# A change to a kernel

A Trainium2 kernel in Tile. Each change is traced through the code before it is run; then its result is given, and at the end why.

## The inputs

From the reference program:

~~~python
kernel_name = 'mk_conv_attn_hybrid_d2_conv_nhwc128_221a8e'
~~~

The reference program's inputs, by name, type and shape:

~~~text
x: float32 [4, 48, 48, 128]
L0_conv_in_proj_w: float32 [512, 128]
L0_conv_conv_w: float32 [256, 1, 3, 3]
L0_conv_conv_b: float32 [256]
L0_conv_x_proj_w: float32 [4, 40, 256]
L0_conv_dt_proj_w: float32 [4, 256, 8]
L0_conv_dt_proj_b: float32 [4, 256]
L0_conv_A_logs: float32 [1024, 16]
L0_conv_Ds: float32 [1024]
L0_conv_norm_g: float32 [256]
L0_conv_norm_b: float32 [256]
L0_conv_out_proj_w: float32 [128, 256]
L1_ffn_sigma: float32 [16]
L1_ffn_phi: float32 [4096, 16]
L1_ffn_M_u: float32 [4, 3, 128, 128]
L1_ffn_M_phi_plus: float32 [4, 16, 128, 128]
L1_ffn_M_phi_minus: float32 [4, 16, 128, 128]
L1_ffn_log_weights: float32 [4]
L1_ffn_gumbel: float32 [4]
~~~

## The kernel

This version passes the check below. Parts that the changes do not touch are left out, as marked.

~~~python
from contextlib import ExitStack
import concourse.bass as bass
import concourse.tile as tile
from concourse import mybir
from concourse.masks import make_identity
from concourse._compat import with_exitstack
F32 = mybir.dt.float32
AF = mybir.ActivationFunctionType
ALU = mybir.AluOpType
AX = mybir.AxisListType
PSUM = bass.MemoryType.PSUM
DRAM = bass.MemoryType.DRAM
P = 128
B, H, W, C = 4, 48, 48, 128
L = H * W
NJ = L // 256
D, NS, R, K = 256, 16, 8, 4
NH = D // P
CS = 384
SUB = 384
NT = L // P
G4, DL, C4, Q4 = 4, 32, 4, 4
KF = 16
NF = 4
LA = L // 2
# ... lines 26 to 31 stand in the diff
class Stage:
    def __init__(self, tc, name, side, **pools):
        self.es = ExitStack()
        for p, (bufs, space) in pools.items():
            setattr(self, p, self.es.enter_context(
                tc.tile_pool(name=f"{name}_{p}", bufs=bufs, side=side, space=space, reuse_waits="tile")))
    def close(self):
        self.es.close()
@with_exitstack
def hybrid_kernel(ctx: ExitStack, tc: tile.TileContext, a: dict, out: bass.AP):
    nc = tc.nc
    ctx.enter_context(tc.manual_schedule())
    wp = ctx.enter_context(tc.tile_pool(name="w", bufs=1, side="left"))
    keep = ctx.enter_context(tc.tile_pool(name="keep", bufs=1, side="left"))
    res = ctx.enter_context(tc.tile_pool(name="res", bufs=1, space=DRAM))
    dram = ctx.enter_context(tc.tile_pool(name="dram", bufs=3, space=DRAM))
    psm = ctx.enter_context(tc.tile_pool(name="psm", bufs=1, side="left", space=PSUM))
    ident = wp.tile([P, P], F32, name="ident")
    make_identity(nc, ident)
    mhalf = wp.tile([P, NT], F32, name="mhalf")
    nc.vector.memset(mhalf, -0.5)
    def load(name, shape, src):
        t = wp.tile(shape, F32, name=name)
        nc.scalar.dma_start(t, src)
        return t
    win = load("win", [P, 2 * D], a["in_proj_wT"])
    cw = load("cw", [P, NH, 9], a["conv_w"].rearrange("(h p) t -> p h t", p=P))
    cb = load("cb", [P, NH], a["conv_b"].rearrange("(h p) -> p h", p=P))
    xw = load("xw", [P, NH, K, 64], a["x_proj_wT"].rearrange("(h p) k r -> p h k r", p=P))
    dtw = load("dtw", [R + 1, K, D], a["dt_proj_wT"])
    A = load("A", [P, K, NH * G4, Q4], a["A_logs"])
    Dk = load("Dk", [P, K, NH], a["Ds"].rearrange("(k h p) -> p k h", p=P, h=NH))
    ng = load("ng", [P, NH], a["norm_g"].rearrange("(h p) -> p h", p=P))
# ... lines 65 to 70 stand in the diff
    nc.scalar.activation(A, A, AF.Exp)
    nc.vector.tensor_scalar_mul(A, A, -1.0)
    dsum = wp.tile([P, NH], F32, name="dsum")
    nc.vector.tensor_add(dsum, Dk[:, 0], Dk[:, 1])
    nc.vector.tensor_add(dsum, dsum, Dk[:, 2])
    nc.vector.tensor_add(dsum, dsum, Dk[:, 3])
    gmean = wp.tile([P, C // 4, 4], F32, name="gmean")
    nc.vector.memset(gmean, 0.25)
    nc.gpsimd.affine_select(gmean, gmean, pattern=[[-4, C // 4], [0, 4]], compare_op=ALU.is_ge,
                            fill=0.0, base=0, channel_multiplier=1)
    nc.gpsimd.affine_select(gmean, gmean, pattern=[[4, C // 4], [0, 4]], compare_op=ALU.is_ge,
                            fill=0.0, base=3, channel_multiplier=-1)
    gmean = gmean.rearrange("p g c -> p (g c)")
    dmean = wp.tile([P, P], F32, name="dmean")
# ... lines 85 to 95 left out
    csum = wp.tile([P, DL], F32, name="csum")
    nc.vector.tensor_reduce(csum, ident.rearrange("p (c j) -> p j c", j=DL), AX.X, ALU.add)
    mone = wp.tile([P, 1], F32, name="mone")
    nc.vector.memset(mone, -1.0)
    shift = wp.tile([P, 1], F32, name="shift")
    nc.vector.memset(shift, -SHIFT)
# ... lines 102 to 126 stand in the diff
        tasks = []
        st = pool.tile([P, L // SUB, 6], F32, tag="gst", name=f"gst{b}")
        g = pool.tile([P, 5], F32, tag="gg", name=f"gg{b}")
        mv = pool.tile([P, 2], F32, tag="gmv", name=f"gmv{b}")
        xT = pool.tile([P, L], F32, tag="xT", name=f"xT{b}")
        xpad = pool.tile([P, H + 2, W + 2], F32, tag="xpad", name=f"xpad{b}")
        nc.gpsimd.memset(xpad, 0.0)
        xc = xcs[b] = [keep.tile([P, H, W], F32, tag=f"xc{h}", name=f"xc{b}_{h}") for h in range(NH)]
# ... lines 135 to 149 stand in the diff
                    nc.vector.bn_aggr(mv, st)
            tasks.append((pe, rest, False))
        def mean():
            now = {}
            def pe():
                now["ps"] = mm_tile(f"gm{b}")
                nc.tensor.matmul(now["ps"][:, 0:1], gmean, mv[:, 0:1], start=True, stop=True)
            def rest():
                nc.vector.tensor_copy(g[:, 0:1], now["ps"][:, 0:1])
                nc.vector.tensor_tensor(g[:, 1:2], mv[:, 0:1], g[:, 0:1], ALU.subtract)
                nc.vector.scalar_tensor_tensor(g[:, 2:3], g[:, 1:2], g[:, 1:2], mv[:, 1:2], ALU.mult, ALU.add)
            tasks.append((pe, rest, True))
        def var():
            now = {}
            def pe():
                now["ps"] = mm_tile(f"gv{b}")
                nc.tensor.matmul(now["ps"][:, 0:1], gmean, g[:, 2:3], start=True, stop=True)
            def rest():
                nc.vector.tensor_scalar_add(g[:, 3:4], now["ps"][:, 0:1], 1e-5)
# ... lines 169 to 173 left out
        def proj(h, i, z):
            now = {}
            def pe():
                now["ps"] = mm_tile(f"ip{b}_{h}_{i}_{z}")
                nc.tensor.matmul(now["ps"][:, :SUB], win[:, z * D + h * P:z * D + (h + 1) * P], xT[:, cols(i)],
                                 start=True, stop=True)
            def rest():
                if z:
                    t = pool.tile([P, SUB], F32, tag=f"z{i % 2}", name=f"z{b}_{h}_{i}")
                    nc.scalar.copy(t, now["ps"][:, :SUB])
                    nc.sync.dma_start(zs[h, :, cols(i)], t)
# ... lines 185 to 215 stand in the diff
            nc.vector.tensor_scalar_mul(yaccs[b][h], xcs[b][h], dsum[:, h:h + 1])
    def in_order(t, k, lo, n):
        if k % 2 == 0:
            return t[:, lo // W:(lo + n) // W, :]
        return t.rearrange("p h w -> p w h")[:, lo // H:(lo + n) // H, :]
    def mm_tile(name):
        return psm.tile([P, 512], F32, tag="mm", name=name)
    class Chunk:
        def __init__(self, b, k, c):
            self.b, self.k, self.lo = b, k, c * CS
# ... lines 226 to 234 left out
        def prep(self, pool):
            k, name, xc = self.k, self.name, xcs[self.b]
            yield
            xd = self.xd = pool.xd.tile([64, CS], F32, tag="xd", name=f"xd{name}")
# ... lines 239 to 269 left out
            def load(h):
                rep = pool.rep.tile([P, 2, G4, CS], F32, tag="rep", name=f"rep{name}_{h}")
                for c in range(C4):
                    nc.sync.dma_start(rep[c * DL:(c + 1) * DL], d[h])
                self.rep.append(rep)
# ... lines 275 to 299 left out
    class Unit:
# ... lines 301 to 305 left out
            self.bt = ps.tile([P, 512], F32, tag="B", name=f"B{self.name}")
            nc.tensor.matmul(self.bt[:, :CS], spread[32:64, self.q].rearrange("p c j -> p (c j)"),
                             self.ch.xd[32:64], start=True, stop=True)
        def enter(self, pool):
            s = self.s = pool.tile([P, G4, CS], F32, tag="s", name=f"s{self.name}")
            bt = self.ch.bc[self.q] if self.pool else self.bt[:, :CS]
            eng = nc.gpsimd if self.pool else nc.vector
            eng.tensor_tensor(s, self.ch.rep[self.h][:, 1], bt.unsqueeze(1).to_broadcast([P, G4, CS]), ALU.mult)
# ... lines 314 to 321 left out
        def times_c(self):
            ch = self.ch
            if not ch.last:
                end = 0 if ch.rev else CS - 1
# ... lines 326 to 346 left out
    def begin_scans(b, pool):
        chunks = [Chunk(b, k, c) for k, c in order]
        preps = [ch.prep(pool) for ch in chunks]
        for cols in preps[0]:
            if cols is not None:
                yield
        for i in FETCHED:
            chunks[0].fetch(i, pool)
        for i in range(2 * EARLY):
# ... lines 356 to 362 stand in the diff
        def more(share):
            while done[0] < share * total:
                cols = next(work, None)
                if cols is None:
                    break
# ... lines 368 to 376 stand in the diff
                done[0] += CS
        def prepare(s):
            ci, j = divmod(s, len(quads))
            for c in [ci + 1] * (j <= TURN + 1) + [ci + 2] * (j >= TURN):
                if c < len(chunks):
                    done[0] += next(preps[c], None) or 0
        def refill(s, i):
            if 0 <= s < len(units) and s // len(quads) + 1 < len(chunks):
                u, nxt = units[s], chunks[s // len(quads) + 1]
                if u.h == NH - 1:
                    nxt.fetch(i + u.q, front)
# ... lines 388 to 392 left out
        for s in range(len(units) + 2):
# ... lines 394 to 409 left out
            if pending:
                pending.pop().add_y()
            refill(s - 3, Q4)
            if s + 1 < len(units) and units[s + 1].pool:
                refill(s + 1, 0)
            if s >= 2:
                units[s - 2].sum_c(back.psy)
                done[0] += CS
                if units[s - 2].q == Q4 - 1:
                    pending.append(units[s - 2])
            more((s + 1) / len(units))
            prepare(s)
# ... lines 422 to 507 stand in the diff
            for q, (lo, w) in enumerate(chunks):
                if i < NT:
                    p = ps.pss.tile([P, 512], F32, tag="s", name=f"s{b}_{i}_{q}")
                    nc.tensor.matmul(p[:, :w], xnT[:, i * P:(i + 1) * P], xnT[:, lo:lo + w], start=True, stop=True)
                    nc.scalar.activation(nxt[:, lo:lo + w], p[:, :w], AF.Exp, bias=shift, accum_out=sm[:, i, q:q + 1])
                if i > 0:
# ... lines 514 to 582 stand in the diff
            for t, src in zip(M, ("M_phi_plus", "M_phi_minus")):
                nc.sync.dma_start(t, a[src][:, k].rearrange("i d e -> d i e"))
            W = pool.two.tile([P, 2, NF, P], F32, tag="W", name=f"W{k}")
            for i in range(NF):
                nc.scalar.activation(W[:, 0, i], ident, AF.Copy, scale=ws[:, k, i:i + 1])
                nc.scalar.activation(W[:, 1, i], nident, AF.Copy, scale=ws[:, k, i:i + 1])
            yield 0
            for q in range(2):
                G = pool.two.tile([P, 3, 2, C], F32, tag="Gm", name=f"Gm{k}_{q}")
                for j in (1, 0):
                    p = ps.psc.tile([P, 3, C], F32, tag="c", name=f"G{k}_{q}_{j}")
                    for i in range(NF):
                        n = NF - 1 - i if j else 1
                        if i == (NF - 1 if j else 0):
                            continue
                        for t in range(2):
                            nc.tensor.matmul(p[:, :n] if j else p[:, NF - 1 - i], W[:, q if t else 0, i],
                                             M[t][:, i].unsqueeze(1).to_broadcast([P, n, C]) if j else M[t][:, i],
                                             start=(t == 0 and (i == 0 or not j)),
                                             stop=(t == 1 and (i == NF - 2 or not j)))
# ... lines 603 to 631 stand in the diff
        u, sums = us[b]
        items = [(blk, k) for blk in BLOCKS for k in range(KF)]
        tts, Gs, Q, U, now, nxt = {}, {}, {}, {}, {}, [0]
        def slots(n):
            (lo, hi, place, extra), k = items[n]
            m = min(3, SLOT // (2 * (hi + 1)))
            return [range(i, min(i + m, 3)) for i in range(0, 3, m)]
        order = [(n, cs) for n in range(len(items)) for cs in slots(n)]
        def fetch(n, c):
            held = next(i for i, (j, cs) in enumerate(order) if j == n and c in cs)
            while nxt[0] < min(held + 4, len(order)):
# ... lines 643 to 659 left out
        def conv(n, c, g):
            (lo, hi, place, extra), k = items[n]
            w = hi - lo
            first = lo - (g == 1 and c != 1)
# ... lines 664 to 668 left out
            for J in range(nb):
                at, kp = max(first, J * P) if J else first, KP[J]
                end = J * P - 1
# ... lines 672 to 682 left out
            else:
                if g == 0:
                    dst, src, q = U[n][:, c - 1::6], p[:, :2 * w], Q[g]
                elif c == 1:
                    dst, src = U[n][:, 2:6:3], p[:, :2 * w]
                    q = Q[g].rearrange("p (e m) -> p e m", e=2)[:, :, 1:]
                else:
                    dst, src, q = U[n][:, 3:5], p[:, 1:1 + 2 * w], Q[g][:, 1:1 + 2 * w]
                src, q = [x if len(x.shape) == 3 else x.rearrange("p (e m) -> p e m", e=2) for x in (src, q)]
                nc.vector.tensor_tensor(dst, src, q, ALU.add)
            yield 2 * (hi - at)
# ... lines 694 to 701 stand in the diff
            nc.sync.dma_start(now["T", n][:hi - lo], td[4 * lo:4 * hi].rearrange("(p j) c -> p j c", j=4))
        def parts(w, extra):
            return ((w, 1), (extra, 0)) if extra else ((w, 0),)
        def ar(n):
            (lo, hi, place, extra), k = items[n]
            w = hi - lo
            p = ps.psp.tile([P, 512], F32, tag="p", name=f"pr{b}_{n}")
# ... lines 709 to 715 stand in the diff
        def project(n):
            (lo, hi, place, extra), k = items[n]
            w = hi - lo
            p = now["p"].rearrange("p f r m -> p (f r) m")
            for q in range(2):
                for v, x in reversed(parts(w, extra)):
                    nc.tensor.matmul(p[:, :, :v], Gs[n][:, q, x, :], U[n][:, 4 * q:4 * q + 4, :v], start=False,
                                     stop=(k == KF - 1 and q == 1 and v == w))
                yield 4 * (w + extra)
            if k == KF - 1:
                now["o"] = pool.one.tile([P, 512], F32, tag="o", name=f"o{b}_{n}")
                nc.scalar.copy(now["o"][:, :4 * w], now["p"].rearrange("p f r m -> p (f r m)"))
        def end(n):
# ... lines 729 to 740 left out
        for n, (_, k) in enumerate(items):
            if k == 0:
                begin(n)
            for c in range(3):
                for g in range(2):
                    yield from conv(n, c, g)
                    fetch(n, c)
                    if (c, g) == (0, 1) and n > 0:
                        yield from project(n - 1)
                        fetch_G(n)
                    elif n == 0 and (c, g) == (0, 0):
                        fetch_G(0)
                    if (c, g) == (1, 1) and k == 0:
                        if n > 0:
                            yield from end(n - 1)
                        yield from ar(n)
# ... lines 757 to 836 stand in the diff
    from concourse.bass_utils import run_bass_kernel_spmd
    i = {n: np.asarray(v) for n, v in inputs.items()}
    l0, l1 = "L0_conv_", "L1_ffn_"
    xw = np.zeros((D, K, 64), np.float32)
    xp = i[l0 + "x_proj_w"].transpose(2, 0, 1)
    xw[:, :, :R] = xp[:, :, :R]
    xw[:, :, 32:] = xp[:, :, R:]
    phi = np.zeros((KF, 2, 2, LF + P + 1), np.float32)
    phi[..., :LF] = i[l1 + "phi"][:L].reshape(LF, 2, 2, KF).transpose(3, 2, 1, 0)[..., ::-1]
# ... lines 846 to 875 left out
~~~

## The check

Each version is built for the chip and then run in the instruction-level simulator with its race detector on. The run must end, and the outputs must be finite and agree with the reference within bounds. A version can fail by a data race, a semaphore race, a deadlock, NaN or inf, wrong values, a read of memory that it has not written, or a refusal by the build. The simulator fills memory that was never written with NaN and refuses most reads of bytes that still belong to an earlier tile. Tile gives a tile its slot at its first write; tiles of one tag take their slots in the order in which the code first writes them, while other ready work may be reordered; a deadlock over slots is found when the kernel is built. The race detector takes semaphore waits and drains, with what follows from them, as order. Queue order serves between TensorE's matmuls and transposes, except in the row-tile case below; on another engine it does not order a compute instruction's write after an earlier compute instruction's read, whatever the distance. It also counts as data races, when nothing orders them, two engines on one PSUM bank and 32-partition quadrant, reads included; two matmuls from different row tiles of one tiling mode into one bank and quadrant; and two Pool instructions in which different Q7 cores both read or both write the same 16 partitions, the cores being counted from each operand's start partition. A wait on an engine's compute instruction covers its earlier compute instructions. Most reads of SBUF or PSUM bytes last written under another tensor's name are refused, padding included.

## Change 1, to the kernel above

~~~diff
--- before.py
+++ after.py
@@ -26,6 +26,7 @@
 LF = LA // 2
 NM = (LF + P - 1) // P
 KP = [min(P, LF - J * P) for J in range(NM)]
+PIECES = [4, 4, 4, 4, 2]
 SLOT = 2 * (LF + 1)
 BLOCKS = [(0, 128, 0, 72), (128, 256, 2, 16), (256, 384, 4, 32), (384, 512, 5, 0), (512, 576, 5, 0)]
 SHIFT = 55.0
@@ -65,6 +66,8 @@
     nb = load("nb", [P, NH], a["norm_b"].rearrange("(h p) -> p h", p=P))
     owg = load("owg", [P, NH, C], a["out_proj_wT"].rearrange("(h p) c -> p h c", p=P))
     owb = wp.tile([P, NH, C], F32, name="owb")
+    nc.vector.tensor_scalar_mul(cw, cw, 0.5)
+    nc.vector.tensor_scalar_mul(cb, cb, 0.5)
     for h in range(NH):
         nc.vector.tensor_scalar_mul(owb[:, h], owg[:, h], nb[:, h:h + 1])
         nc.vector.tensor_scalar_mul(owg[:, h], owg[:, h], ng[:, h:h + 1])
@@ -102,25 +105,27 @@
     carry = wp.tile([P, NH, Q4, G4], F32, name="carry")
     zs = res.tile([NH, P, L], F32, name="zd")
     td = res.tile([L, C], F32, name="td")
-    ud = res.tile([P, 2 + L], F32, name="ud")
+    ud = res.tile([P, 4, 1 + LF], F32, name="ud")
     gd = res.tile([KF, P, 2, 2 * NF - 2, C], F32, name="gd")
     mud = res.tile([P, 2 * NF - 2, 3, C], F32, name="mud")
     fd = res.tile([KF, 3, 2, LF + P], F32, name="fd")
-    def tokens(x):
-        return x.rearrange("(J p f) c -> p J f c", p=P, f=2)
+    def tokens(x, J):
+        n = PIECES[J]
+        return x[512 * J:512 * J + P * n].rearrange("(p j) c -> p j c", j=n)
     def exp_ln():
         nc.scalar.preload_act_table_set("natural_log_exp_and_others")
-    def normed_block(x, d, eps, pool, name):
+    def normed(x, d, eps, small, sq, name):
         k, m = x.shape[:2]
-        s, v = [pool.tile([P, NT], F32, tag=f"ln_{n}", name=f"ln_{n}{name}")[:k, :m] for n in "sv"]
-        sq = pool.tile([P, NT // 3, C], F32, tag="ln_sq", name=f"ln_sq{name}")[:k, :m]
+        s, v = [small.tile([P, 6], F32, tag=f"ln_{n}", name=f"ln_{n}{name}")[:k, :m] for n in "sv"]
         nc.vector.tensor_reduce(s, x, AX.X, ALU.add)
         nc.vector.tensor_scalar_mul(s, s, 1.0 / C)
         nc.vector.tensor_tensor(d, x, s.unsqueeze(2).to_broadcast([k, m, C]), ALU.subtract)
-        nc.scalar.activation(sq, d, AF.Square)
-        nc.vector.tensor_reduce(v, sq, AX.X, ALU.add)
+        nc.scalar.activation(sq[:k], d, AF.Square)
+        yield
+        nc.vector.tensor_reduce(v, sq[:k], AX.X, ALU.add)
         nc.vector.tensor_scalar(v, v, 1.0 / C, eps, ALU.mult, ALU.add)
         nc.gpsimd.tensor_tensor(v, v, mhalf[:k, :m], ALU.pow)
+        yield
         nc.vector.tensor_tensor(d, d, v.unsqueeze(2).to_broadcast([k, m, C]), ALU.mult)
     xcs, yaccs, us = {}, {}, {}
     def prologue(b, pool, mm_tile):
@@ -135,15 +140,19 @@
         rows, parts = SUB // W, SUB // P
         def cols(i):
             return slice(i * SUB, (i + 1) * SUB)
+        xs = {}
+        def load_x(i):
+            if i < L // SUB:
+                xs[i] = pool.tile([P, parts, C], F32, tag=f"tok{i % 4}", name=f"x{b}_{i}")
+                nc.sync.dma_start(xs[i], a["x"][b, cols(i)].rearrange("(i p) c -> p i c", p=P))
         def enter(i):
             now = {}
             def pe():
-                x = pool.tile([P, parts, C], F32, tag=f"tok{i % 2}", name=f"x{b}_{i}")
-                nc.sync.dma_start(x, a["x"][b, cols(i)].rearrange("(i p) c -> p i c", p=P))
                 now["ps"] = mm_tile(f"tr{b}_{i}")
                 for t in range(parts):
-                    nc.tensor.transpose(now["ps"][:, t * P:(t + 1) * P], x[:, t], ident)
+                    nc.tensor.transpose(now["ps"][:, t * P:(t + 1) * P], xs[i][:, t], ident)
             def rest():
+                load_x(i + 4)
                 nc.vector.tensor_copy(xT[:, cols(i)], now["ps"][:, :SUB])
                 nc.vector.bn_stats(st[:, i], xT[:, cols(i)])
                 if i == L // SUB - 1:
@@ -185,31 +194,54 @@
                     return
                 nc.scalar.copy(xpad[:, 1 + i * rows:1 + (i + 1) * rows, 1:W + 1],
                                now["ps"][:, :SUB].rearrange("p (r w) -> p r w", w=W))
-                if i == L // SUB - 1:
-                    nc.vector.tensor_scalar(xc[h], xpad[:, 0:H, 0:W], cw[:, h, 0:1], cb[:, h:h + 1],
-                                            ALU.mult, ALU.add)
-                    for t in range(1, 9):
-                        dy, dx = divmod(t, 3)
-                        nc.vector.scalar_tensor_tensor(xc[h], xpad[:, dy:dy + H, dx:dx + W], cw[:, h, t:t + 1], xc[h],
-                                                       ALU.mult, ALU.add)
             tasks.append((pe, rest, not (h or i or z)))
+        def nothing():
+            pass
+        def taps(h):
+            def tap(t):
+                dy, dx = divmod(t, 3)
+                x = xpad[:, dy:dy + H, dx:dx + W]
+                if t == 0:
+                    nc.vector.tensor_scalar(xc[h], x, cw[:, h, 0:1], cb[:, h:h + 1], ALU.mult, ALU.add)
+                else:
+                    nc.vector.scalar_tensor_tensor(xc[h], x, cw[:, h, t:t + 1], xc[h], ALU.mult, ALU.add)
+            return [(nothing, lambda t=t: tap(t), t == 0) for t in range(9)]
+        def silu(h):
+            flat = xc[h].rearrange("p h w -> p (h w)")
+            ts = {}
+            def tanh(i):
+                ts[i] = pool.tile([P, 2 * SUB], F32, tag=f"th{i % 2}", name=f"th{b}_{h}_{i}")
+                nc.scalar.activation(ts[i], flat[:, 2 * i * SUB:2 * (i + 1) * SUB], AF.Tanh)
+            def times(i):
+                v = flat[:, 2 * i * SUB:2 * (i + 1) * SUB]
+                nc.vector.scalar_tensor_tensor(v, ts[i], 1.0, v, ALU.add, ALU.mult)
+            return [(lambda i=i: tanh(i), lambda i=i: times(i), i == 0) for i in range(3)]
         n = L // SUB
+        for i in range(4):
+            load_x(i)
         for i in range(n):
             enter(i)
         mean()
         var()
         for i in range(n):
             proj(0, i, 0)
+        zs_ = []
         for h in range(NH):
             for i in range(n):
                 proj(h, i, 1)
+                zs_.append(tasks.pop())
+        conv0 = taps(0)
+        for i in range(9):
+            tasks.append(conv0[i])
+            tasks.append(zs_[i])
         for i in range(n):
             proj(1, i, 0)
+            if i % 2:
+                tasks.append(zs_[9 + i // 2])
+                tasks.append(silu(0)[i // 2])
+        tasks.extend(taps(1))
+        tasks.extend(silu(1))
         return tasks
-    def activate(b):
-        for h in range(NH):
-            nc.scalar.activation(xcs[b][h], xcs[b][h], AF.Silu)
-        exp_ln()
     def start_y(b):
         yaccs[b] = [keep.tile([P, H, W], F32, tag=f"ya{h}", name=f"ya{b}_{h}") for h in range(NH)]
         for h in range(NH):
@@ -356,7 +388,7 @@
             if next(preps[1]) is not None:
                 yield
         yield chunks, preps
-    def scans(b, chunks, preps, front, back, work, work_cols):
+    def scans(b, chunks, preps, front, sp, back, work, work_cols):
         units = [Unit(ch, h, q) for ch in chunks for h, q in quads]
         total = len(chunks) * CHUNK_COLS + work_cols
         done = [0]
@@ -368,9 +400,9 @@
                 done[0] += cols
         def enter(s):
             if s + 2 < len(units) and units[s + 2].pool:
-                units[s + 2].enter(back.s)
+                units[s + 2].enter(sp.s)
             if 0 <= s + 1 < len(units) and not units[s + 1].pool:
-                units[s + 1].enter(back.s)
+                units[s + 1].enter(sp.s)
         def spread(s):
             if s < len(units) and not units[s].pool:
                 units[s].spread(back.psB)
@@ -422,86 +454,90 @@
         for u in pending:
             u.add_y()
         assert next(work, None) is None
-    def epilogue(b, T, pool, ps):
+    def epilogue(b, T, xn, xnT, tmp, pool, ps):
         yf = [t.rearrange("p h w -> p (h w)") for t in yaccs.pop(b)]
-        blocks = [(J, min(2, NJ - J)) for J in range(0, NJ, 2)]
+        zr, mu, o, sq, rd, lns, pt = {}, {}, {}, {}, {}, {}, {}
         var = ps.one.tile([P, 512], F32, tag="var", name=f"var{b}")
-        sq, zr = {}, {}
-        nc.sync.dma_start(T, tokens(a["x"][b]))
-        def center(i):
-            J, m = blocks[i]
-            at, n = slice(256 * J, 256 * (J + m)), 256 * m
-            mu = ps.two.tile([P, 512], F32, tag="mu", name=f"mu{b}_{i}")
+        def at(J):
+            return slice(512 * J, 512 * J + P * PIECES[J])
+        def load_z(J):
+            n = P * PIECES[J]
+            zr[J] = tmp.tile([P, NH, 512], F32, tag=f"zr{J}", name=f"zr{b}_{J}")
+            nc.sync.dma_start(zr[J][:, :, :n], zs[:, :, at(J)].rearrange("h p t -> p h t"))
+            nc.sync.dma_start(T[:, 4 * J:4 * J + PIECES[J]], tokens(a["x"][b], J))
+        def means(J):
+            n = P * PIECES[J]
+            mu[J] = ps.two.tile([P, 512], F32, tag="mu", name=f"mu{b}_{J}")
             for h in range(NH):
-                nc.tensor.matmul(mu[:, :n], dmean, yf[h][:, at], start=(h == 0), stop=(h == NH - 1))
-            sq[i] = pool.tile([P, NH, 512], F32, tag=f"esq{i % 2}", name=f"sq{b}_{i}")
+                nc.tensor.matmul(mu[J][:, :n], dmean, yf[h][:, at(J)], start=(h == 0), stop=(h == NH - 1))
+            nc.scalar.activation(zr[J][:, :, :n], zr[J][:, :, :n], AF.Silu)
+        def center(J):
+            n = P * PIECES[J]
+            sq[J] = tmp.tile([P, NH, 512], F32, tag=f"esq{J % 2}", name=f"sq{b}_{J}")
             for h in range(NH):
-                v = yf[h][:, at]
-                nc.vector.tensor_tensor(v, v, mu[:, :n], ALU.subtract)
-                nc.scalar.activation(sq[i][:, h, :n], v, AF.Square)
-        def variance(i):
-            J, m = blocks[i]
-            for t in range(2 * m):
+                v = yf[h][:, at(J)]
+                nc.vector.tensor_tensor(v, v, mu[J][:, :n], ALU.subtract)
+                nc.scalar.activation(sq[J][:, h, :n], v, AF.Square)
+        def gate(J):
+            n = PIECES[J]
+            for j in range(n):
                 for h in range(NH):
-                    nc.tensor.matmul(var[:, 2 * J + t:2 * J + t + 1],
-                                     sq[i][:, h, 256 * (t // 2) + t % 2:256 * (t // 2 + 1):2],
-                                     dmean[:, 0:1], start=(h == 0), stop=(h == NH - 1))
-        def gate(i):
-            J, m = blocks[i]
-            at, n = slice(256 * J, 256 * (J + m)), 256 * m
-            zr[i] = pool.tile([P, NH, 512], F32, tag=f"zr{i % 2}", name=f"zr{b}_{i}")
-            nc.sync.dma_start(zr[i][:, :, :n], zs[:, :, at].rearrange("h p t -> p h t"))
-            nc.scalar.activation(zr[i][:, :, :n], zr[i][:, :, :n], AF.Silu)
+                    nc.tensor.matmul(var[:, 4 * J + j:4 * J + j + 1], sq[J][:, h, j:P * n:n], dmean[:, 0:1],
+                                     start=(h == 0), stop=(h == NH - 1))
             for h in range(NH):
-                v = yf[h][:, at]
-                nc.vector.tensor_tensor(v, v, zr[i][:, h, :n], ALU.mult)
-        def project(i):
-            J0, m = blocks[i]
-            for J in range(J0, J0 + m):
-                o = ps.two.tile([P, 2, 2, C], F32, tag="mu", name=f"op{b}_{J}")
-                for f in range(2):
+                v = yf[h][:, at(J)]
+                nc.vector.tensor_tensor(v, v, zr[J][:, h, :P * n], ALU.mult)
+            rd[J] = tmp.tile([P, 4], F32, tag=f"rd{J}", name=f"rd{b}_{J}")[:, :n]
+            nc.vector.tensor_scalar_add(rd[J], var[:, 4 * J:4 * J + n], 1e-5)
+            nc.gpsimd.tensor_tensor(rd[J], rd[J], mhalf[:, :n], ALU.pow)
+        def project(J, j0):
+            n = PIECES[J]
+            if j0 >= n:
+                return
+            o[J, j0] = p = ps.two.tile([P, 2, 2, C], F32, tag="o", name=f"op{b}_{J}_{j0}")
+            for f in range(2):
+                for i, (x, w) in enumerate(((yf, owg), ([zr[J][:, h] for h in range(NH)], owb))):
+                    lo = 512 * J * (i == 0) + j0 + f
                     for h in range(NH):
-                        nc.tensor.matmul(o[:, 0, f], yf[h][:, 256 * J + f:256 * (J + 1):2], owg[:, h],
+                        nc.tensor.matmul(p[:, i, f], x[h][:, lo:lo + P * n - j0 - f:n], w[:, h],
                                          start=(h == 0), stop=(h == NH - 1))
-                    for h in range(NH):
-                        nc.tensor.matmul(o[:, 1, f], zr[i][:, h, 256 * (J - J0) + f:256 * (J - J0 + 1):2], owb[:, h],
-                                         start=(h == 0), stop=(h == NH - 1))
-                for f in range(2):
-                    t = T[:, J, f]
-                    nc.vector.scalar_tensor_tensor(t, o[:, 0, f], rd[:, 2 * J + f:2 * J + f + 1], t, ALU.mult, ALU.add)
-                nc.vector.tensor_tensor(T[:, J], T[:, J], o[:, 1], ALU.add)
-        n = len(blocks)
-        for i in range(n + 1):
-            if i < n:
-                center(i)
-            if i > 0:
-                variance(i - 1)
-        rd = pool.tile([P, NT], F32, tag="rd", name=f"rd{b}")
-        nc.vector.tensor_scalar_add(rd, var[:, :NT], 1e-5)
-        nc.gpsimd.tensor_tensor(rd, rd, mhalf, ALU.pow)
-        for i in range(n + 1):
-            if i < n:
-                gate(i)
-            if i > 0:
-                project(i - 1)
-        exp_ln()
-    def attention(b, T, pool, ps):
+        def add(J, j0):
+            if j0 >= PIECES[J]:
+                return
+            p = o.pop((J, j0))
+            for f in range(2):
+                t = T[:, 4 * J + j0 + f]
+                nc.vector.scalar_tensor_tensor(t, p[:, 0, f], rd[J][:, j0 + f:j0 + f + 1], t, ALU.mult, ALU.add)
+            t = T[:, 4 * J + j0:4 * J + j0 + 2]
+            nc.vector.tensor_tensor(t, t, p[:, 1], ALU.add)
+        def norm(J):
+            if J not in lns:
+                n = PIECES[J]
+                sq = pool.two.tile([P, 4, C], F32, tag="ln_sq", name=f"asq{b}_{J}")[:, :n]
+                lns[J] = normed(T[:, 4 * J:4 * J + n], xn[:, 4 * J:4 * J + n], 1e-5, pool.two, sq, f"a{b}_{J}")
+            next(lns[J], None)
+        def turned(J):
+            pt[J] = ps.two.tile([P, 512], F32, tag="tr", name=f"xtr{b}_{J}")
+            for j in range(PIECES[J]):
+                nc.tensor.transpose(pt[J][:, j * P:(j + 1) * P], xn[:, 4 * J + j], ident)
+        def kept(J):
+            nc.scalar.copy(xnT[:, at(J)], pt.pop(J)[:, :P * PIECES[J]])
+        for J in range(len(PIECES)):
+            load_z(J)
+        stages = [means, center, gate, lambda J: project(J, 0), lambda J: (project(J, 2), add(J, 0)),
+                  lambda J: add(J, 2), norm, norm, norm, turned, kept]
+        for slot in range(len(PIECES) + len(stages) - 1):
+            for s, stage in reversed(list(enumerate(stages))):
+                if 0 <= slot - s < len(PIECES):
+                    stage(slot - s)
+                    yield
+    def attention(b, xn, xnT, oT, den, pool, ps):
         chunks = [(lo, min(512, L - lo)) for lo in range(0, L, 512)]
-        xn = pool.one.tile([P, NJ, 2, C], F32, tag="xn", name=f"xn{b}")
-        xnT = pool.one.tile([P, L], F32, tag="xnT", name=f"xnT{b}")
-        for i in range(3):
-            x, d = (t.rearrange("p J f c -> p (J f) c")[:, 6 * i:6 * i + 6] for t in (T, xn))
-            normed_block(x, d, 1e-5, pool.two, f"a{b}_{i}")
-            for J in range(3 * i, 3 * i + 3):
-                p = ps.pss.tile([P, 512], F32, tag="s", name=f"xtr{b}_{J}")
-                for f in range(2):
-                    nc.tensor.transpose(p[:, f * P:(f + 1) * P], xn[:, J, f, :], ident)
-                nc.scalar.copy(xnT[:, 256 * J:256 * (J + 1)], p[:, :256])
         sm = pool.one.tile([P, NT, len(chunks)], F32, tag="sm", name=f"sm{b}")
         po = [ps.pso.tile([P, 512], F32, tag=f"o{q}", name=f"o{b}_{q}") for q in range(len(chunks))]
         def values(i, e, q):
             lo, w = chunks[q]
-            nc.tensor.matmul(po[q][:, :w], xn[:, i // 2, i % 2, :], e[:, lo:lo + w], start=(i == 0), stop=(i == NT - 1))
+            nc.tensor.matmul(po[q][:, :w], xn[:, i], e[:, lo:lo + w], start=(i == 0), stop=(i == NT - 1))
         e = None
         for i in range(NT + 1):
             nxt = pool.two.tile([P, L], F32, tag="e", name=f"e{b}_{i}") if i < NT else None
@@ -514,69 +550,72 @@
                     values(i - 1, e, q)
                 yield
             e = nxt
-        oT = pool.one.tile([P, L], F32, tag="oT", name=f"oT{b}")
         for q, (lo, w) in enumerate(chunks):
             if q % 2:
                 nc.scalar.copy(oT[:, lo:lo + w], po[q][:, :w])
             else:
                 nc.vector.tensor_copy(oT[:, lo:lo + w], po[q][:, :w])
-        den = pool.one.tile([P, NT], F32, tag="den", name=f"den{b}")
         nc.vector.tensor_reduce(den, sm, AX.X, ALU.add)
         nc.vector.reciprocal(den, den)
-        yield
-        for i in range(0, NT, 2):
-            p = ps.pss.tile([P, 512], F32, tag="s", name=f"otr{b}_{i}")
-            for f in range(2):
-                nc.tensor.transpose(p[:, f * P:(f + 1) * P], oT[:, (i + f) * P:(i + f + 1) * P], ident)
-            for f in range(2):
-                t = T[:, i // 2, f, :]
-                nc.vector.scalar_tensor_tensor(t, p[:, f * P:(f + 1) * P], den[:, i + f:i + f + 1], t, ALU.mult, ALU.add)
-            yield
     MIX_COLS = KF * 2 * 2 * (6 + 3) * C
     ws = wp.tile([P, KF, NF], F32, name="ws")
     def weights(one):
-        ph = one.tile([KF, 2, 2, LF + P + 1], F32, name="ph")
-        nc.sync.dma_start(ph, a["phi"])
-        fc = one.tile([KF, 3, 2, LF + P], F32, name="fc")
-        n = LF + P
-        nc.vector.tensor_copy(fc[:, 0], ph[:, :, 0, :n])
-        nc.vector.tensor_sub(fc[:, 1], ph[:, :, 1, 1:], ph[:, :, 0, :n])
-        nc.vector.tensor_sub(fc[:, 2], ph[:, :, 1, :n], ph[:, :, 0, :n])
-        nc.sync.dma_start(fd, fc)
-        lg, gu, hard, wts = [one.tile([P, NF], F32, name=n) for n in ("lg", "gu", "hard", "wts")]
-        nc.sync.dma_start(lg, a["log_weights"].partition_broadcast(P))
-        nc.sync.dma_start(gu, a["gumbel"].partition_broadcast(P))
+        def load(name, shape, src):
+            t = one.tile(shape, F32, name=name)
+            nc.scalar.dma_start(t, src)
+            return t
+        lg = load("lg", [P, NF], a["log_weights"].partition_broadcast(P))
+        gu = load("gu", [P, NF], a["gumbel"].partition_broadcast(P))
+        sg = load("sg", [P, KF], a["sigma"].partition_broadcast(P))
+        ph = load("ph", [KF, 2, 2, LF + P + 1], a["phi"])
+        mu = load("mu", [P, NF, 3, C], a["M_u"].rearrange("i j d e -> d i j e"))
+        for i in range(6):
+            yield
+        hard, wts = [one.tile([P, NF], F32, name=n) for n in ("hard", "wts")]
         m = one.tile([P, 2], F32, name="m")
         nc.vector.tensor_add(lg, lg, gu)
         nc.vector.tensor_reduce(m[:, 0:1], lg, AX.X, ALU.max)
         nc.vector.tensor_scalar(lg, lg, m[:, 0:1], None, ALU.subtract)
         nc.scalar.activation(lg, lg, AF.Exp)
+        yield
+        fc = one.tile([KF, 3, 2, LF + P], F32, name="fc")
+        n = LF + P
+        nc.vector.tensor_copy(fc[:, 0], ph[:, :, 0, :n])
+        yield
+        nc.vector.tensor_sub(fc[:, 1], ph[:, :, 1, 1:], ph[:, :, 0, :n])
+        yield
+        nc.vector.tensor_sub(fc[:, 2], ph[:, :, 1, :n], ph[:, :, 0, :n])
+        nc.scalar.dma_start(fd, fc)
+        yield
         nc.vector.tensor_reduce(m[:, 0:1], lg, AX.X, ALU.add)
         nc.vector.reciprocal(m[:, 0:1], m[:, 0:1])
         nc.vector.tensor_scalar_mul(lg, lg, m[:, 0:1])
         nc.vector.tensor_reduce(m[:, 0:1], lg, AX.X, ALU.max)
         nc.vector.tensor_scalar(hard, lg, m[:, 0:1], None, ALU.is_equal)
         nc.vector.memset(m[:, 1:2], 1.0)
+        yield
         for i in range(NF):
             nc.vector.tensor_tensor(hard[:, i:i + 1], hard[:, i:i + 1], m[:, 1:2], ALU.mult)
             nc.vector.tensor_tensor(m[:, 1:2], m[:, 1:2], hard[:, i:i + 1], ALU.subtract)
         nc.vector.tensor_sub(wts, hard, lg)
         nc.vector.tensor_add(wts, wts, lg)
-        sg, quarter = [one.tile([P, KF], F32, name=n) for n in ("sg", "quarter")]
-        nc.sync.dma_start(sg, a["sigma"].partition_broadcast(P))
+        yield
+        quarter = one.tile([P, KF], F32, name="quarter")
         nc.vector.memset(quarter, 0.25)
         nc.gpsimd.tensor_tensor(sg, sg, quarter, ALU.pow)
-        for i in range(NF):
-            nc.vector.tensor_scalar_mul(ws[:, :, i], sg, wts[:, i:i + 1])
-        mu = one.tile([P, NF, 3, C], F32, name="mu")
-        nc.sync.dma_start(mu, a["M_u"].rearrange("i j d e -> d i j e"))
         mum = one.tile([P, 2 * NF - 2, 3, C], F32, name="mum")
         nc.vector.tensor_scalar_mul(mum[:, 5], mu[:, 0], wts[:, 0:1])
         for i in range(1, NF):
             nc.vector.tensor_scalar_mul(mum[:, 6 - 2 * i], mu[:, i], wts[:, i:i + 1])
             if i < NF - 1:
                 nc.vector.tensor_tensor(mum[:, 5 - 2 * i], mum[:, 7 - 2 * i], mum[:, 6 - 2 * i], ALU.add)
-        nc.sync.dma_start(mud, mum)
+            yield
+        nc.scalar.dma_start(mud, mum)
+        for i in range(NF):
+            nc.vector.tensor_scalar_mul(ws[:, :, i], sg, wts[:, i:i + 1])
+        zero = one.tile([P, 4, 1], F32, name="zero")
+        nc.vector.memset(zero, 0.0)
+        nc.scalar.dma_start(ud[:, :, 0:1], zero)
     def mixture(pool, ps):
         for k in range(KF):
             M = [pool.two.tile([P, NF, C], F32, tag=f"M{j}", name=f"M{j}_{k}") for j in range(2)]
@@ -603,29 +642,54 @@
                             yield n * C
                     nc.scalar.copy(G[:, :, j], p)
                 nc.sync.dma_start(gd[k, :, q], G.rearrange("p s j c -> p (s j) c"))
-    def begin_stu(b, T, pool, ps):
+    TAIL_COLS = 1000
+    def tail(b, T, oT, den, pool, ps):
         u = keep.tile([P, NM, 4, C], F32, tag="u", name=f"u{b}")
         sums = keep.tile([P, NM, 2, C], F32, tag="us", name=f"us{b}")
         us[b] = u, sums
-        nc.sync.dma_start(tokens(td), T)
-        t = pool.one.tile([P, NM, 4, C], F32, tag="tu", name=f"tu{b}")
-        whole = L // 512
-        nc.sync.dma_start(t[:, :whole], td[:512 * whole].rearrange("(J p j) c -> p J j c", p=P, j=4))
-        nc.sync.dma_start(t[:KP[-1], whole], td[512 * whole:].rearrange("(p j) c -> p j c", j=4))
-        uT = pool.one.tile([P, 2 + L], F32, tag="uT", name=f"uT{b}")
-        nc.vector.memset(uT[:, 0:2], 0.0)
-        yield
-        for J in range(NM):
+        po, pu, lns, ts, uTs = {}, {}, {}, {}, {}
+        def turned(J):
+            po[J] = ps.psc.tile([P, 512], F32, tag="c", name=f"otr{b}_{J}")
+            for j in range(PIECES[J]):
+                i = 4 * J + j
+                nc.tensor.transpose(po[J][:, j * P:(j + 1) * P], oT[:, i * P:(i + 1) * P], ident)
+        def added(J):
+            for j in range(PIECES[J]):
+                t = T[:, 4 * J + j]
+                nc.vector.scalar_tensor_tensor(t, po[J][:, j * P:(j + 1) * P], den[:, 4 * J + j:4 * J + j + 1], t,
+                                               ALU.mult, ALU.add)
+            ts[J] = T[:, 4 * J:4 * J + 4] if J < NM - 1 else pool.one.tile([P, 4, C], F32, tag="tu", name=f"tu{b}")
+        def stored(J):
+            nc.sync.dma_start(tokens(td, J), T[:, 4 * J:4 * J + PIECES[J]])
+        def loaded(J):
+            if J == NM - 1:
+                nc.sync.dma_start(ts[J][:KP[J]], td[512 * J:].rearrange("(p j) c -> p j c", j=4))
+        def wait(J):
+            pass
+        def norm(J):
             k = KP[J]
-            normed_block(t[:k, J], u[:k, J], 1e-5, pool.two, f"u{b}_{J}")
-            nc.vector.tensor_tensor(sums[:k, J], u[:k, J, 0:2], u[:k, J, 2:4], ALU.add)
-            yield
-            p = ps.pss.tile([P, 512], F32, tag="s", name=f"utr{b}_{J}")
+            if J not in lns:
+                sq = pool.one.tile([P, 4, C], F32, tag="sq", name=f"usq{b}_{J}")
+                lns[J] = normed(ts[J][:k], u[:k, J], 1e-5, pool.two, sq, f"u{b}_{J}")
+            if next(lns[J], True):
+                nc.vector.tensor_tensor(sums[:k, J], u[:k, J, 0:2], u[:k, J, 2:4], ALU.add)
+        def uturned(J):
+            k = KP[J]
+            pu[J] = ps.psc.tile([P, 512], F32, tag="c", name=f"utr{b}_{J}")
             for j in range(4):
-                nc.tensor.transpose(p[:, j * k:(j + 1) * k], u[:k, J, j], ident[:k, :k])
-            nc.scalar.copy(uT[:, 2 + 512 * J:2 + 512 * J + 4 * k].rearrange("c (p j) -> c j p", j=4),
-                           p[:, :4 * k].rearrange("c (j p) -> c j p", j=4))
-        nc.sync.dma_start(ud, uT)
+                nc.tensor.transpose(pu[J][:, j * k:(j + 1) * k], u[:k, J, j], ident[:k, :k])
+        def kept(J):
+            uTs[J] = pool.two.tile([P, 4 * P], F32, tag="uT", name=f"uT{b}_{J}")[:, :4 * KP[J]]
+            nc.scalar.copy(uTs[J], pu.pop(J)[:, :4 * KP[J]])
+        def ustored(J):
+            nc.sync.dma_start(ud[:, :, 1 + P * J:1 + P * J + KP[J]], uTs[J].rearrange("c (j p) -> c j p", j=4))
+        stages = [turned, added, stored, loaded, wait, norm, norm, norm, uturned, kept, ustored]
+        for slot in range(NM + len(stages) - 1):
+            for s, stage in reversed(list(enumerate(stages))):
+                if 0 <= slot - s < NM:
+                    stage(slot - s)
+            yield TAIL_COLS
+    TAIL_COLS_ALL = TAIL_COLS * (NM + 10)
     STU_COLS = sum(KF * 12 * sum(hi - max(lo, J * P) for J in range((hi + P - 1) // P))
                    + (2 * KF + 3) * 4 * (hi - lo + extra) + 4 * (hi - lo) for lo, hi, place, extra in BLOCKS)
     def stu(b, pool, ps):
@@ -694,8 +758,9 @@
         def begin(n):
             (lo, hi, place, extra), k = items[n]
             m = 2 if extra else 1
-            now["x"] = pool.one.tile([P, 2 + 512], F32, tag="ux", name=f"ux{b}_{n}")
-            nc.sync.dma_start(now["x"][:, :2 + 4 * (hi - lo)], ud[:, 4 * lo:4 * hi + 2])
+            now["x"] = pool.one.tile([P, 6, P], F32, tag="ux", name=f"ux{b}_{n}")
+            nc.sync.dma_start(now["x"][:, 2:, :hi - lo], ud[:, :, 1 + lo:1 + hi])
+            nc.sync.dma_start(now["x"][:, :2, :hi - lo], ud[:, 2:, lo:hi])
             now["mu"] = pool.one.tile([P, 2, 3, C], F32, tag="mue", name=f"mue{b}_{n}")
             nc.sync.dma_start(now["mu"][:, :m], mud[:, place:place + m])
             now["T", n] = pool.two.tile([P, 4, C], F32, tag="res", name=f"res{b}_{n}")
@@ -709,7 +774,7 @@
             now["p"] = p = p[:, :4 * w].rearrange("p (f r m) -> p f r m", f=2, r=2)
             for i, (v, x) in enumerate(parts(w, extra)):
                 for j in range(3):
-                    src = now["x"][:, 2 - j:2 - j + 4 * w].rearrange("p (m r f) -> p f r m", f=2, r=2)
+                    src = now["x"][:, 2 - j:6 - j].rearrange("p (r f) m -> p f r m", f=2)
                     nc.tensor.matmul(p[:, :, :, :v], now["mu"][:, x, j, :], src[:, :, :, :v],
                                      start=(i == 0 and j == 0), stop=False)
             yield 3 * 4 * (w + extra)
@@ -757,80 +822,99 @@
         yield from project(len(items) - 1)
         yield from end(len(items) - 1)
     SB = bass.MemoryType.SB
-    def run(tasks, lag):
+    BEGIN = 25
+    def run(tasks, lag, other):
         open_ = []
         for pe, rest, after in tasks:
+            next(other, None)
             while open_ and (after or len(open_) == lag):
                 open_.pop(0)()
             pe()
             open_.append(rest)
         for rest in open_:
             rest()
-    def last(gen):
-        for x in gen:
+        for _ in other:
+            pass
+    def begun(pieces):
+        for x in pieces:
             pass
         return x
+    def later(b, held, ps):
+        tmp = Stage(tc, f"u{b}", "right", one=(1, SB), two=(2, SB))
+        yield from tail(b, held.T, held.oT, held.den, tmp, ps)
+        tmp.close()
+        held.close()
+        pool = Stage(tc, f"s{b}", "right", one=(1, SB), two=(2, SB), four=(4, SB))
+        yield from stu(b, pool, ps)
+        pool.close()
+    def exp_tanh():
+        nc.scalar.preload_act_table_set("exp_and_others")
     turn = Stage(tc, "p", "left", one=(1, SB))
     begin0 = Stage(tc, "pp", "right", mm=(4, PSUM))
-    run(prologue(0, turn.one, lambda name: begin0.mm.tile([P, 512], F32, tag="t", name=name)), 3)
-    activate(0)
+    once = Stage(tc, "once", "right", one=(1, SB))
+    exp_tanh()
+    run(prologue(0, turn.one, lambda name: begin0.mm.tile([P, 512], F32, tag="t", name=name)), 3, weights(once.one))
+    exp_ln()
     turn.close()
+    once.close()
     begin0.close()
-    front = Stage(tc, "f0", "left", one=(1, SB), xd=(3, SB), rep=(3, SB))
-    begun = last(begin_scans(0, front))
+    front = Stage(tc, "f0", "left", one=(1, SB), xd=(2, SB), rep=(3, SB))
+    first = begun(begin_scans(0, front))
     start_y(0)
-    once = Stage(tc, "once", "right", one=(1, SB))
-    weights(once.one)
-    once.close()
+    held = None
     for b in range(B):
-        back = Stage(tc, f"b{b}", "right", s=(6, SB), one=(1, SB), two=(2, SB), four=(4, SB),
-                     psa=(2, PSUM), psy=(1, PSUM), psB=(1, PSUM), psc=(2, PSUM), psp=(1, PSUM))
+        sp = Stage(tc, f"h{b}", "left", s=(6, SB))
+        ps = Stage(tc, f"b{b}", "right", psa=(2, PSUM), psy=(1, PSUM), psB=(1, PSUM), psc=(2, PSUM), psp=(1, PSUM))
         if b == 0:
-            work, cols = mixture(back, back), MIX_COLS
+            mixed = Stage(tc, "m", "right", two=(2, SB))
+            scans(b, *first, front, sp, ps, mixture(mixed, ps), MIX_COLS)
+            mixed.close()
         else:
-            work, cols = stu(b - 1, back, back), STU_COLS
-        scans(b, *begun, front, back, work, cols)
-        back.close()
+            scans(b, *first, front, sp, ps, later(b - 1, held, ps), STU_COLS + TAIL_COLS_ALL)
+        ps.close()
+        sp.close()
         front.close()
         turn = Stage(tc, f"t{b}", "left", one=(1, SB))
+        held = Stage(tc, f"k{b}", "right", one=(1, SB))
+        held.T = T = held.one.tile([P, NT, C], F32, tag="T", name=f"T{b}")
+        held.oT = held.one.tile([P, L], F32, tag="oT", name=f"oT{b}")
+        held.den = held.one.tile([P, NT], F32, tag="den", name=f"den{b}")
         back = Stage(tc, f"a{b}", "right", one=(1, SB), two=(2, SB))
-        T = back.one.tile([P, NJ, 2, C], F32, tag="T", name=f"T{b}")
-        ps = Stage(tc, f"e{b}", "right", one=(1, PSUM), two=(3, PSUM))
-        epilogue(b, T, turn.one, ps)
+        xn = back.one.tile([P, NT, C], F32, tag="xn", name=f"xn{b}")
+        xnT = back.one.tile([P, L], F32, tag="xnT", name=f"xnT{b}")
+        more = b + 1 < B
+        parts = [f for pe, rest, _ in (prologue(b + 1, turn.one, mm_tile) if more else []) for f in (pe, rest)]
+        ps = Stage(tc, f"e{b}", "right", one=(1, PSUM), two=(2, PSUM))
+        for i, _ in enumerate(epilogue(b, T, xn, xnT, turn.one, back, ps)):
+            if i % 2 and parts:
+                parts.pop(0)()
         ps.close()
         ps = Stage(tc, f"ap{b}", "right", pss=(2, PSUM), pso=(1, PSUM))
-        tasks = prologue(b + 1, turn.one, mm_tile) if b + 1 < B else []
-        parts = [f for pe, rest, _ in tasks for f in (pe, rest)]
-        at = attention(b, T, back, ps)
-        for i in range((NT + 1) * 5):
+        at = attention(b, xn, xnT, held.oT, held.den, back, ps)
+        slots = (NT + 1) * 5
+        share = len(parts) / (slots - BEGIN)
+        left = len(parts)
+        for i in range(slots - BEGIN):
             next(at)
-            if i % 4 < 3 and parts:
+            while len(parts) > left - share * (i + 1):
                 parts.pop(0)()
-        assert not parts
         turn.close()
-        if b + 1 < B:
-            activate(b + 1)
-            front = Stage(tc, f"f{b + 1}", "left", one=(1, SB), xd=(3, SB), rep=(3, SB))
+        if more:
+            exp_ln()
+            front = Stage(tc, f"f{b + 1}", "left", one=(1, SB), xd=(2, SB), rep=(3, SB))
             pieces = begin_scans(b + 1, front)
-        else:
-            pieces = iter(())
-        begun = None
-        def piece():
-            return next(pieces, begun) or begun
-        for _ in at:
-            begun = piece()
-        for _ in begin_stu(b, T, back, ps):
-            begun = piece()
-        for x in pieces:
-            begun = x or begun
-        if b + 1 < B:
-            start_y(b + 1)
+        first = None
+        for i, _ in enumerate(at):
+            if more and not first:
+                first = next(pieces)
+                if first:
+                    start_y(b + 1)
         ps.close()
         back.close()
-    back = Stage(tc, "end", "right", one=(1, SB), two=(2, SB), four=(4, SB), psc=(4, PSUM), psp=(1, PSUM))
-    for _ in stu(B - 1, back, back):
+    ps = Stage(tc, "end", "right", psc=(4, PSUM), psp=(1, PSUM))
+    for _ in later(B - 1, held, ps):
         pass
-    back.close()
+    ps.close()
 def kernel(**inputs):
     import numpy as np
     import concourse.bacc as bacc
~~~

### Trace

1. The diff, in order.
   - New `PIECES` (sums to 18).
   - `cw` and `cb` are halved.
   - `ud` becomes `[P,4,1+LF]`. `tokens` takes a block. `normed` is a generator with tiles `ln_s`, `ln_v` and a caller's `sq`.
   - Prologue: x loads run four ahead (`tok0..3`); the taps become tasks; Silu becomes Tanh plus a multiply (`th0`, `th1`).
   - `scans` takes `sp` for `s`.
   - Epilogue becomes an 11-stage pipeline (PSUM tags `var`, `mu`, `o`, `tr`; SBUF `zr0..4`, `esq`, `rd`) that also makes `xn` and `xnT`.
   - Attention loses its head and tail. `weights` yields pieces. `begin_stu` becomes `tail`.
   - `begin` and `ar` read the phase-split `ud`.
   - Driver: `held`, `later`, `BEGIN`, `xd` from 3 to 2, new stage order.

2. Halved weights. The taps give v = x/2. `times` computes (tanh(v)+1)*v, which is x*sigmoid(x). Three pieces of 768 cover 2304. The values agree.

3. Prologue order through `run` with lag 3. `conv0[0]` has `after` set, so all xpad copies are issued first. Rests leave in FIFO order, so tap 8 of head 0 precedes the first `proj(1,0,0)` copy into xpad. `silu(0)[0]` flushes before it reads xc. `zs_` has 12 entries, 0..8 used beside the taps and 9, 10, 11 at i = 1, 3, 5. `load_x(i + 4)` reuses the slot of x(i), whose transposes stand in the earlier pe. All are covered.

4. Does `silu(1)` block on `th0`? After the flush, tanh0 and tanh1 are issued. At the third task `open_` holds 2, below lag 3, so tanh2 takes `th0` while times0 is still unwritten in the code. Tanh2 on ScalarE must wait for times0 on VectorE. Times0 needs only tanh0, already ahead on ScalarE, and nothing before it on VectorE needs tanh2. That is no cycle. In the loop, pe and rest alternate, so the case does not arise there.

5. `weights` beside the prologue. The task count is 6+1+1+6+18+12+9+3 = 56, and the generator is drained at the end. `ws`, `mud`, `fd` and column 0 of `ud` are written before `mixture` or `stu` is traced. `once` is on the right and `turn` on the left, so either may close first.

6. Epilogue PSUM: `one` 1, `two` 3 tags times 2, `psm` 1: 8 banks. For `o` in one slot, reversed order gives add(J-1,2), then project(J,2), add(J,0), project(J+1,0). Live tiles never exceed 2. `mu`: center(J) runs before means(J+1). The groups in `var` open and close one at a time, so a start that clears the bank's bits loses nothing, as the Trainium skill's PSUM page requires.

7. Epilogue indices. J=0: `sq[J][:, h, j:512:4]` has 128 columns, tokens 4p+j. J=4: n=2, `j:256:2`, 128 columns. `project(4,0)`, f=1: lo=2049, end 2049+256-1=2304, step 2, 128 columns. `project(4,2)` returns, and so does `add(4,2)`. T columns 16:18 hold tokens 2048+2p+j, the same order. Consistent.

8. Reading `zs` for b while the prologue of b+1 writes it: all `load_z` calls precede the first epilogue yield, and z tasks come later, so Tile records the write after the read. The yaccs and xc tiles of the old b are past their last use, or released before the new first write.

9. Attention order. `xnT[:, at(J)]` column j*128+p is the token of `xn[p, 4J+j]`. Scores, values, `sm` and `den` all use the index i=4J+j. The transposed `oT` block i lands on T[:, i]. The permutation cancels. PSUM: `pss` 2, `pso` 5, `psm` 1: 8.

10. `normed` called three times. `ln_v` is written in piece 2 and read in piece 3. In a slot, piece 3 of J precedes piece 2 of J+1. `sq` with one buffer in `tail`: piece 2 of J reads before piece 1 of J+1 writes. `next(lns[J], True)` gives None at yields and True at the end, so `sums` is computed once, after d is final.

11. `tail` J=4: stored from 128 partitions by 2, loaded into `tu[:64]` by 4, and normed only on 64. Tile orders the td store before the load. `psc` tag `c`: at most two live. Slots: 5+11-1=15, equal to NM+10, so the column total matches.

12. `ud`. Column 1+m of phase j is u[4m+j], column 0 is zero. `x[:, :2]` takes phases 2 and 3 one column earlier. `x[:, 2-j:6-j]` at row 2r+f is position 4m+2r+f-j, the old meaning. Only `:v` columns are read, v at most the width loaded. No unwritten byte is read.

13. Driver counts. Parts 112; the epilogue yields 55, pops 27; 85 remain over 95-25=70 slots. Could `left - share * 70` fall below zero and pop an empty list? 17/14 rounds down by 0.43 ulp, times 70 about 6.7e-15, below half an ulp of 85 (7.1e-15), so the product is 85 exactly. For the last b, 0 > 0 is false. The remaining 25 yields must cover `begin_scans`; the yield count of `prep` is not printed.

14. Stacks. Right: held, then tmp; tmp closes, held closes, then the `s` pool. Left: front, then sp. Both nested. The closing code after the last yield runs in `more`, before `assert next(work, None) is None`.

15. `xd` with 2 slots. Chunk ci+2 begins at j>=TURN, and its first `next` stops at the bare `yield` before the tile. Its first write then waits for the last `spread` of chunk ci. If those spreads were still ahead on TensorE behind a matmul that needs the new xd, it would be a deadlock. Entries run one or two units ahead, so for a TURN in the second half the last spreads are already issued. TURN and the call sites are left out; no printed line shows the failure.

16. Space in attention, roughly: wp 17, keep 51, turn 63, right side 59 KiB, about 190 against 208. In the scans `s` only changed sides, and xd shrank.

17. Forecast: no fault follows from printed lines. The riskiest new access is the xd reuse at two slots, followed by tanh2 on `th0`. The first is eased by the bare `yield` in `prep` and the lead of the spreads, the second closes because times0 needs only tanh0. A pass is the likelier result, with a slot deadlock as the main alternative.

Verdict before the run: it passes the check (chance of passing: 72 in 100).

### Result

The version passed the check. It also gave the right result on a Trainium2 chip.

## Why change 1 passed

A near version deadlocked:

~~~text
DeadlockException: Deadlock detected!
Tile rd0_2_7602 (needed by I-7603, InstTensorScalarPtr from kernel.py::491) is waiting for a slot of tag 'rd0' of pool 't0_one' (bufs=1); all of that tag's slots are held by rd0_0_7504.
Tile zr0_4_7549 (needed by I-7550, InstDMACopy from kernel.py::466) is waiting for a slot of tag 'zr1' of pool 't0_one' (bufs=1); all of that tag's slots are held by zr0_1_7471.
Tile op0_1_2_7623 (needed by I-7624, InstMatmult from kernel.py::504) is waiting for a slot of tag 'o' of pool 'e0_two' (bufs=2); all of that tag's slots are held by op0_0_2_7569, op0_1_0_7581.
[cut]
~~~

From that version to this one:

~~~diff
--- before.py
+++ after.py
@@ -216,5 +216,5 @@
                 v = flat[:, 2 * i * SUB:2 * (i + 1) * SUB]
                 nc.vector.scalar_tensor_tensor(v, ts[i], 1.0, v, ALU.add, ALU.mult)
-            return [(lambda i=i: tanh(i), lambda i=i: times(i), False) for i in range(3)]
+            return [(lambda i=i: tanh(i), lambda i=i: times(i), i == 0) for i in range(3)]
         n = L // SUB
         for i in range(4):
@@ -463,5 +463,5 @@
         def load_z(J):
             n = P * PIECES[J]
-            zr[J] = tmp.tile([P, NH, 512], F32, tag=f"zr{J % 3}", name=f"zr{b}_{J}")
+            zr[J] = tmp.tile([P, NH, 512], F32, tag=f"zr{J}", name=f"zr{b}_{J}")
             nc.sync.dma_start(zr[J][:, :, :n], zs[:, :, at(J)].rearrange("h p t -> p h t"))
             nc.sync.dma_start(T[:, 4 * J:4 * J + PIECES[J]], tokens(a["x"][b], J))
@@ -488,9 +488,7 @@
                 v = yf[h][:, at(J)]
                 nc.vector.tensor_tensor(v, v, zr[J][:, h, :P * n], ALU.mult)
-            rd[J] = tmp.tile([P, 4], F32, tag=f"rd{J % 2}", name=f"rd{b}_{J}")[:, :n]
+            rd[J] = tmp.tile([P, 4], F32, tag=f"rd{J}", name=f"rd{b}_{J}")[:, :n]
             nc.vector.tensor_scalar_add(rd[J], var[:, 4 * J:4 * J + n], 1e-5)
             nc.gpsimd.tensor_tensor(rd[J], rd[J], mhalf[:, :n], ALU.pow)
-            if J + 3 < len(PIECES):
-                load_z(J + 3)
         def project(J, j0):
             n = PIECES[J]
@@ -525,5 +523,5 @@
         def kept(J):
             nc.scalar.copy(xnT[:, at(J)], pt.pop(J)[:, :P * PIECES[J]])
-        for J in range(3):
+        for J in range(len(PIECES)):
             load_z(J)
         stages = [means, center, gate, lambda J: project(J, 0), lambda J: (project(J, 2), add(J, 0)),
~~~

The easiest break was slot reuse inside the epilogue's reversed 11-stage pipeline. `gate(J)` is stage 2 and writes `rd[J]`. The last reader, `add(J, 2)`, is stage 5.

The near version used `tag=f"rd{J % 2}"`. In slot 4 it writes `gate(2)`'s `tensor_scalar_add` into `rd0_2`. The last read of `rd0_0`, in `add(0, 2)`, is written only in slot 5. Both run on VectorE under `tc.manual_schedule()`, so the write waits for a read queued behind it. That is the message's first line: `rd0_2_7602` waits, `rd0_0_7504` holds the slot.

The other two lines are likely downstream. `op0_1_2_7623` needs `op0_0_2_7569` freed by that same blocked `add(0, 2)`. `zr0_4_7549`, written by `load_z(J + 3)` in `gate(1)` under `zr{J % 3}`, needs `zr0_1` freed after `project(1, 2)`, which is the blocked matmul.

This version has `tag=f"rd{J}"` and `tag=f"zr{J}"`, with all five `load_z` calls before the stages. Every J owns its slot, so no epilogue write to these tags waits on a later stage. The rule, that a tile needs a free slot at its first write, is the stated Tile rule and is shown by the message. The remaining shared tags hold: reversed order puts `add(J-1, 2)` before `project(J, 2)`, and `gate(J)` before `center(J+1)`.

The trace in hindsight. The pass was forecast, but the step that should have decided it is absent. Step 6 follows `o`, `mu` and `var`. No step follows the SBUF lifetimes of `rd` (stage 2 to 5) or `zr` (loaded first, last read at stage 4), where the near version hung, and step 17 names `xd` and `th0` as riskiest instead.

Recounts agree: 56 tasks, 55 yields, 27 pops, 85 parts over 70 slots, 15 tail slots, 8 banks.

Step 15 rested on the left-out `TURN` and call sites, step 13 on the unprinted yields of `prep`, and step 16 on a rough sum. The pass settles these doubts, and the `th0` doubt of step 4, for this build.

To carry over. When a loop becomes a software pipeline issued in reversed stage order, check for each tag, SBUF as well as PSUM, that the last reader of the tile holding the slot is written before the next tile's first write, above all when both run on one engine.
